# A change to a kernel

A Trainium2 kernel in raw Bass. Each change is traced through the code before it is run; then its result is given, and at the end why.

## The inputs

From the reference program:

~~~python
kernel_name = 'mk_decoder_preln_d1_seqx_r4_b1fb13'
~~~

The reference program's inputs, by name, type and shape:

~~~text
x: float32 [16, 128, 512]
ctx_2048: float32 [16, 128, 512]
mask_BxS2_ik0: int32 [16, 128]
L0_attn_Wqkv: float32 [512, 1536]
L0_attn_bqkv: float32 [1536]
L0_attn_Wo: float32 [512, 512]
L0_attn_bo: float32 [512]
L0_xattn_Wq: float32 [512, 512]
L0_xattn_bq: float32 [512]
L0_xattn_Wk: float32 [512, 512]
L0_xattn_bk: float32 [512]
L0_xattn_Wv: float32 [512, 512]
L0_xattn_bv: float32 [512]
L0_xattn_Wo: float32 [512, 512]
L0_xattn_bo: float32 [512]
L0_xattn_ln_gamma: float32 [512]
L0_xattn_ln_beta: float32 [512]
L0_xattn_residual_scale: float32 []
L0_ffn_gate_weight: float32 [64, 512]
L0_ffn_Wg: float32 [64, 352, 512]
L0_ffn_Wu: float32 [64, 352, 512]
L0_ffn_Wd: float32 [64, 512, 352]
L0_ffn_Sg: float32 [704, 512]
L0_ffn_Su: float32 [704, 512]
L0_ffn_Sd: float32 [512, 704]
~~~

## The kernel

This version passes the check below. Parts that the changes do not touch are left out, as marked.

~~~python
import concourse.bass as bass
from concourse import mybir
import math
from contextlib import ExitStack
F32 = mybir.dt.float32
F32R = mybir.dt.float32r
BF16 = mybir.dt.bfloat16
I32 = mybir.dt.int32
U32 = mybir.dt.uint32
ALU = mybir.AluOpType
ACT = mybir.ActivationFunctionType
AX = mybir.AxisListType.X
P = 128
BATCH, SEQ, H = 16, 128, 512
T = BATCH * SEQ
KC = H // P
NH, HD = 16, 32
HPC = P // HD
SCALE = float(HD) ** -0.5
LN_EPS = 1e-5
LANES = 2
E, TOPK, GROUPS, TOPG = 64, 6, 8, 3
GSIZE = E // GROUPS
CAP = 192
SLOTS = E * CAP
NEG = -10000.0
# ... lines 27 to 32 stand in the diff
    pe.matmul(out, al, bh, start=first, stop=False)
    pe.matmul(out, ah, bl, start=False, stop=False)
    return pe.matmul(out, ah, bh, start=False, stop=last)
def transpose4(pe, bank, src, ident):
    for c in range(KC):
        ins = pe.transpose(bank[:, c * P:(c + 1) * P], src[:, c * P:(c + 1) * P], ident)
# ... lines 39 to 42 left out
def weight_pieces(w_in, others):
    pieces = []
    for t, srcs in enumerate([w_in] + [[w] for w in others]):
        at = 0
        for src in srcs:
# ... lines 48 to 52 left out
class Steps:
    def __init__(self, eng, sem):
        self.eng, self.sem, self.n = eng, sem, 0
    def link(self, ins):
        self.n += 1
        ins.then_inc(self.sem, 1)
        self.eng.wait_ge(self.sem, self.n)
XQ = 4
# ... lines 61 to 77 left out
def self_phase(nc, x_in, pieces, bqkv, bo, out_x, stage, ident, ahead):
    with ExitStack() as ctx:
        def sb(name, shape, dt=F32):
            return ctx.enter_context(nc.sbuf_tensor("s_" + name, shape, dt))
        def pb(name):
            return ctx.enter_context(nc.psum_tensor("s_" + name, [P, 512], F32))
        sems = []
        def sem(name):
            sems.append(nc.alloc_semaphore("s_" + name))
            return sems[-1]
        def ring(make, name, n, *a):
            return [make(f"{name}{b}", *a) for b in range(n)]
        proj_use, ex_use = self_uses()
        W = XQ * P
# ... lines 92 to 94 left out
        bias_v = sb("bias_v", [P, H])
        bias_out = sb("bias_out", [P, H])
        minus_half = sb("minus_half", [P, 1])
        eps = sb("eps", [P, 1])
        mark = sb("mark", [P, 1])
# ... lines 100 to 116 left out
        attn = sb("attn", [P, H])
        aT = [sb("aT_hi", [P, KC, P], F32R), sb("aT_lo", [P, KC, P], F32R)]
        xr = ring(sb, "xr", 2, [P, H])
        xb = ring(sb, "xb", 2, [P, H])
# ... lines 121 to 124 left out
        s_vec = sem("vec_loaded")
        s_const = sem("const_ready")
        s_ident = sem("ident_ready")
        s_stage = [sem(f"stage_loaded{n}") for n in range(STAGES)]
# ... lines 129 to 136 left out
        s_pj = sem("projection_in_psum")
# ... lines 138 to 148 left out
        s_ah = sem("attnT_hi_ready")
        s_al = sem("attnT_lo_ready")
        s_xb = sem("residual_ready")
        s_st = ring(sem, "x1_stored", 2)
        s_dve, s_pool = sem("dve_step"), sem("pool_step")
# ... lines 154 to 159 left out
        def filled(use):
            return proj_use[use] + 1
# ... lines 162 to 170 left out
        def _(sp):
# ... lines 172 to 175 left out
            def load_w(n):
                if n >= STAGES:
                    sp.wait_ge(s_lo, n - STAGES + 1)
                src, (_, _, _, m) = pieces[n]
                sp.dma_start(stage[:, n % STAGES, 0:m], src).then_inc(s_stage[n % STAGES], 16)
# ... lines 181 to 217 left out
        def _(pool):
# ... lines 219 to 239 left out
            def attn_lo(t):
                pool.wait_ge(s_ah, t + 1)
                if t:
                    pool.wait_ge(s_pj, filled(("o", t - 1)))
                pool.tensor_tensor(aT[1][:].rearrange("p c s -> p (c s)"), attn[:],
                                   aT[0][:].rearrange("p c s -> p (c s)").bitcast(F32), ALU.subtract).then_inc(s_al, 1)
# ... lines 246 to 262 left out
        def _(act):
            act.dma_start(bias_qk[:], bqkv[0:2 * H].rearrange("(c p) -> p c", p=P),
                          allow_slow_non_contiguous=True).then_inc(s_vec, 16)
            act.dma_start(bias_v[:], bqkv[2 * H:3 * H].partition_broadcast(P)).then_inc(s_vec, 16)
            act.dma_start(bias_out[:], bo.partition_broadcast(P)).then_inc(s_vec, 16)
            def split_hi(n):
                (hi, _), m = split_piece(n)
                act.wait_ge(s_stage[n % STAGES], 16 * (n // STAGES + 1))
                act.activation(hi, stage[:, n % STAGES, 0:m], ACT.Copy).then_inc(s_hi, 1)
            def x_hi(t):
                act.wait_ge(s_xt, t + 1)
                act.activation(xT[t // XQ % 2][0][:, :, t % XQ * P:(t % XQ + 1) * P],
                               ex[ex_of(t)][:].rearrange("p (k s) -> p k s", k=KC), ACT.Copy).then_inc(s_xh, 1)
# ... lines 276 to 339 left out
        def _(dve):
            chain = Steps(dve, s_dve)
            link = chain.link
            def split_lo(n):
                (hi, lo), m = split_piece(n)
                dve.wait_ge(s_hi, n + 1)
                dve.tensor_tensor(lo, stage[:, n % STAGES, 0:m], hi.bitcast(F32), ALU.subtract).then_inc(s_lo, 1)
            def norm_stats(t):
                dve.wait_ge(s_x[t % 3], 16 * (t // 3 + 1))
                link(dve.bn_stats(stats[t % 2][:], x_sb[t % 3][:]))
                dve.memset(scratch[:], 0.0)
                dve.bn_aggr(mv[t % 2][:], stats[t % 2][:]).then_inc(s_var, 1)
# ... lines 352 to 357 left out
            def x_lo(t):
                cols = slice(t % XQ * P, (t % XQ + 1) * P)
                hi, lo = xT[t // XQ % 2]
                b = ex_of(t)
                dve.wait_ge(s_xh, t + 1)
                dve.tensor_tensor(lo[:, :, cols], ex[b][:].rearrange("p (k s) -> p k s", k=KC), hi[:, :, cols].bitcast(F32),
                                  ALU.subtract).then_inc(s_er[b], 1)
# ... lines 365 to 442 left out
        def _(pe):
# ... lines 444 to 451 left out
            def turn_x(t):
                pe.wait_ge(s_xn, t + 1)
                transpose4(pe, exchange(ex_of(t), ("x", t)), xn[t % 2], ident[:]).then_inc(s_xt, 1)
            def project_qk(q, i):
                out = fill(("qk", q, i))
                hi, lo = xT[q % 2]
                cols = slice(i * P, (i + 1) * P)
# ... lines 459 to 461 left out
                ins.then_inc(s_pj, 1)
            def project_v(t):
# ... lines 464 to 466 left out
                cols = slice(2 * H, 3 * H)
# ... lines 468 to 470 left out
                ins.then_inc(s_pj, 1)
            def project_out(t):
                out = fill(("o", t))
                pe.wait_ge(s_al, t + 1)
# ... lines 475 to 477 left out
                ins.then_inc(s_pj, 1)
# ... lines 479 to 526 left out
            for t in range(BATCH):
                q, r = divmod(t, XQ)
                more = q + 1 < QUADS
                if more and r == 0:
                    for b in range(2):
                        last = XQ * (q + 2) - 2 + b
                        pe.wait_ge(s_er[ex_of(last)], exchanged(ex_of(last), ("x", last)))
# ... lines 534 to 544 left out
                if t + 2 * XQ < BATCH:
                    turn_x(t + 2 * XQ)
                if t:
                    if t == 1:
                        pe.wait_ge(s_lo, 4 * KC)
                    project_out(t - 1)
# ... lines 551 to 558 stand in the diff
    n = q + 1
    if n >= QUADS:
# ... lines 561 to 570 left out
def cross_context(t):
    q, r = divmod(t, XQ)
    if q + 2 >= QUADS:
        return []
# ... lines 575 to 581 stand in the diff
    for t in range(BATCH + DRAIN):
        units = cross_units(t)
# ... lines 584 to 588 left out
        if 1 <= t <= BATCH:
            proj += [("o", t - 1)]
# ... lines 591 to 597 stand in the diff
        if t < BATCH:
            ex[0] += [("pv", t)]
            ex[1] += [("sum", t)]
    return {u: n for n, u in enumerate(proj)}, [{u: n for n, u in enumerate(e)} for e in ex]
def cross_phase(nc, x_in, ctx_in, pieces, vecs, out_x, stage, loaded_before, route, ident):
    with ExitStack() as ctx:
        def sb(name, shape, dt=F32):
            return ctx.enter_context(nc.sbuf_tensor("c_" + name, shape, dt))
        def pb(name):
            return ctx.enter_context(nc.psum_tensor("c_" + name, [P, 512], F32))
        sems = []
        def sem(name):
            sems.append(nc.alloc_semaphore("c_" + name))
            return sems[-1]
        def ring(make, name, n, *a):
            return [make(f"{name}{b}", *a) for b in range(n)]
        proj_use, ex_use = cross_uses()
# ... lines 615 to 620 stand in the diff
        wo = [sb("wo_hi", [P, KC, H], F32R), sb("wo_lo", [P, KC, H], F32R)]
        gate = [sb("gate_hi", [P, KC, E], F32R), sb("gate_lo", [P, KC, E], F32R)]
        bias_q = sb("bias_q", [P, KC])
        bias_k = sb("bias_k", [P, KC])
        bias_v = sb("bias_v", [P, H])
        bias_out = sb("bias_out", [P, H])
# ... lines 627 to 633 stand in the diff
        scratch = sb("scratch", [P, 1])
        imask = sb("imask", [P, BATCH], I32)
        attend = sb("attend", [P, BATCH])
        not_bias = sb("not_bias", [P, BATCH])
# ... lines 638 to 641 left out
        before_me = sb("before_me", [P, P], BF16)
        all_ones = sb("all_ones", [P, P], BF16)
        diag_pos = sb("diag_pos", [P, P], BF16)
# ... lines 645 to 652 left out
        ctx_sb = ring(sb, "ctx", 2, [P, H])
        xT = [sb("xT_hi", [P, KC, W], F32R), sb("xT_lo", [P, KC, W], F32R)]
        cT = [sb("cT_hi", [P, KC, W], F32R), sb("cT_lo", [P, KC, W], F32R)]
# ... lines 656 to 661 left out
        attn = sb("attn", [P, H])
        aT = [sb("aT_hi", [P, KC, P], F32R), sb("aT_lo", [P, KC, P], F32R)]
        xb = ring(sb, "xb", 2, [P, H])
        x3 = ring(sb, "x3", 2, [P, H])
        stats2 = sb("dstats", [P, 6])
        mv2 = sb("dmv", [P, 2])
        fac = sb("fac", [P, 1])
        stats3 = sb("fstats", [P, 6])
# ... lines 670 to 716 stand in the diff
        s_sc, s_exp, s_clip = sem("scores_in_psum"), sem("exp_ready"), sem("scores_bounded")
        s_sum, s_rinv, s_rb = sem("sums_in_psum"), sem("rinv_ready"), sem("rinv_in_psum")
        s_pv, s_ah, s_al = sem("pv_in_psum"), sem("attnT_hi_ready"), sem("attnT_lo_ready")
        s_xb = sem("residual_ready")
        s_var2, s_fac, s_x3 = sem("delta_var_ready"), sem("delta_factor_ready"), sem("x3_ready")
        s_var3, s_rstd3, s_xf = sem("x3_var_ready"), sem("x3_rstd_ready"), sem("xf_ready")
        s_st, s_stf = ring(sem, "x3_stored", 2), ring(sem, "xf_stored", 2)
# ... lines 724 to 726 left out
        s_ws, s_zero, s_sct = sem("write_slots_ready"), sem("table_cleared"), sem("tokens_scattered")
        s_last, s_lst = sem("last_tokens_ready"), sem("last_tokens_stored")
        s_dve, s_pool = sem("dve_step"), sem("pool_step")
# ... lines 730 to 735 left out
        def filled(use):
            return proj_use[use] + 1
        def emptied(use):
            return proj_use[use] // 2 + 1
        def exchanged(b, use):
# ... lines 741 to 746 stand in the diff
        @block.sync
        def _(sp):
            def load_x(m):
                if m >= XR:
# ... lines 751 to 761 stand in the diff
                sp.wait_ge(s_lo, n - STAGES + 1)
                src, (_, _, _, m) = pieces[n]
                sp.dma_start(stage[:, n % STAGES, 0:m], src).then_inc(s_stage[n % STAGES], 16)
            def store(t):
                sp.wait_ge(s_x3, t + 1)
# ... lines 767 to 786 stand in the diff
            load_xr(0)
# ... lines 788 to 799 left out
            sp.wait_ge(s_sct, 16 * TOPK * BATCH)
            table = route["table"][0:SLOTS, :].rearrange("(e c) o -> e (c o)", c=CAP)
            sp.dma_start(table[:, CAP - 1:CAP], last_tok[:], allow_slow_non_contiguous=True).then_inc(s_lst, 16)
# ... lines 803 to 807 left out
        def _(pool):
            chain = Steps(pool, s_pool)
            lk = chain.link
            lk(pool.memset(minus_half[:], -0.5))
            lk(pool.memset(eps[:], LN_EPS))
            def inv_std(m):
                pool.wait_ge(s_var, m + 1)
                lk(pool.tensor_tensor(rstd[m % XR][:], mv[m % XR][:, 1:2], eps[:], ALU.add))
                pool.tensor_tensor(rstd[m % XR][:], rstd[m % XR][:], minus_half[:], ALU.pow).then_inc(s_rstd, 1)
            def context_lo(m):
                cols = slice(m % XQ * P, (m % XQ + 1) * P)
# ... lines 819 to 848 stand in the diff
                                            ).then_inc(s_sct, 16)
            def constants():
                lk(pool.memset(pick[:], 0.0))
                lk(pool.affine_select(out=pick[:], in_=pick[:], pattern=[[-1, KC], [1, HD]],
# ... lines 853 to 861 left out
                lk(pool.memset(all_ones[:], 1.0))
                lk(pool.affine_select(out=before_me[:], in_=all_ones[:], pattern=[[1, P]],
                                      compare_op=ALU.is_gt, fill=0.0, base=0, channel_multiplier=-1))
                lk(pool.iota(diag_pos[:], pattern=[[1, P]], base=1, channel_multiplier=0,
# ... lines 866 to 872 stand in the diff
                lk(pool.iota(token[:], pattern=[[P, BATCH]], base=0, channel_multiplier=1,
                             allow_small_or_imprecise_dtypes=True))
                lk(pool.iota(dump[:], pattern=[[P * TOPK, BATCH], [1, TOPK]], base=SLOTS,
                             channel_multiplier=TOPK, allow_small_or_imprecise_dtypes=True))
                lk(pool.iota(tbase[:], pattern=[[P, BATCH]], base=-1, channel_multiplier=0,
# ... lines 878 to 920 stand in the diff
                    act.wait_ge(loaded_before, 16 * before)
                else:
                    act.wait_ge(s_stage[n % STAGES], 16 * (n // STAGES))
# ... lines 924 to 933 stand in the diff
                act.wait_ge(s_xt, m + 1)
                if m >= XQ:
                    act.wait_ge(s_pj, filled(("q", m // XQ - 1, KC - 1)))
                act.activation(xT[0][:, :, cols], ex[1][:].rearrange("p (k s) -> p k s", k=KC), ACT.Copy).then_inc(s_xh, 1)
            def unit_out(use):
# ... lines 939 to 941 left out
                act.wait_ge(s_pj, filled(use))
# ... lines 943 to 946 left out
                dst, b, scale = (qT, bias_q, SCALE) if kind == "q" else (kT[q % 2], bias_k, 1.0)
                act.activation(dst[:, i, :], pj[bank_of(use)][:], ACT.Identity, bias=b[:, i:i + 1],
                               scale=scale).then_inc(s_pr[bank_of(use)], 1)
            def exps(t, j):
                act.wait_ge(s_clip, HPC * t + j + 1)
                act.activation(prT[:, j, :, :], prT[:, j, :, :], ACT.Exp,
                               scale=attend[:, t:t + 1], bias=not_bias[:, t:t + 1]).then_inc(s_exp, 1)
# ... lines 954 to 958 left out
            def attn_hi(t):
                act.wait_ge(s_er[0], exchanged(0, ("pv", t)))
                if t:
                    act.wait_ge(s_pj, filled(("o", t - 1)))
                act.activation(aT[0][:].rearrange("p c s -> p (c s)"), attn[:], ACT.Copy).then_inc(s_ah, 1)
# ... lines 964 to 968 left out
            def route_exp(t):
                g = group_of(t)
                act.wait_ge(s_lm, t + 1)
                if g >= 2:
# ... lines 973 to 999 stand in the diff
                late = [u for u in (cross_units(t - 1)[2:3] if t else []) if u[0] == "q" and u[2] == 0]
# ... lines 1001 to 1033 left out
        def _(dve):
            chain = Steps(dve, s_dve)
            link = chain.link
            def step_aside():
                dve.memset(scratch[:], 0.0)
            def split_lo(n):
# ... lines 1040 to 1045 stand in the diff
                step_aside()
                dve.bn_aggr(mv[m % XR][:], stats[m % XR][:]).then_inc(s_var, 1)
            def normed(m):
                dve.wait_ge(s_rstd, m + 1)
                dve.tensor_scalar(x_sb[m % XR][:], x_sb[m % XR][:], mv[m % XR][:, 0:1], rstd[m % XR][:, 0:1], ALU.subtract,
                                  ALU.mult).then_inc(s_xn, 1)
            def x_lo(m):
                cols = slice(m % XQ * P, (m % XQ + 1) * P)
                dve.wait_ge(s_xh, m + 1)
                dve.tensor_tensor(xT[1][:, :, cols], ex[1][:].rearrange("p (k s) -> p k s", k=KC),
                                  xT[0][:, :, cols].bitcast(F32), ALU.subtract).then_inc(s_er[1], 1)
            def unit_out(use):
                if use[0] != "v":
                    return
                t = use[1]
                dve.wait_ge(s_pj, filled(use))
                if t >= VR:
                    dve.wait_ge(s_pv, t - VR + 1)
                dve.tensor_tensor(v_sb[t % VR][:], pj[bank_of(use)][:], bias_v[:], ALU.add).then_inc(s_pr[bank_of(use)], 1)
# ... lines 1065 to 1070 left out
            def row_sums(t):
# ... lines 1072 to 1074 left out
                dve.reciprocal(rinv[:], ex[1][:, 0:P]).then_inc(s_er[1], 1)
            def attn_out(t):
                dve.wait_ge(s_pv, t + 1)
                dve.wait_ge(s_er[1], exchanged(1, ("rb", t)))
                if t:
                    dve.wait_ge(s_al, t)
                dve.tensor_tensor(attn[:], ex[0][:], rb[:], ALU.mult).then_inc(s_er[0], 1)
            def output(t):
                use = ("o", t)
                dve.wait_ge(s_pj, filled(use))
                dve.tensor_tensor(dlt, pj[bank_of(use)][:], bias_out[:], ALU.add).then_inc(s_pr[bank_of(use)], 1)
# ... lines 1086 to 1088 left out
                dve.bn_aggr(mv2[:], stats2[:]).then_inc(s_var2, 1)
            def delta(t):
                dve.wait_ge(s_fac, t + 1)
# ... lines 1092 to 1095 left out
                dve.scalar_tensor_tensor(x3[t % 2][:], dlt, fac[:, 0:1], xb[t % 2][:], ALU.mult, ALU.add).then_inc(s_x3, 1)
# ... lines 1097 to 1100 left out
            def final_norm(t):
                dve.wait_ge(s_rstd3, t + 1)
                if t >= 2:
                    dve.wait_ge(s_stf[t % 2], 16 * (t // 2))
                    dve.wait_ge(s_ft, t - 1)
                dve.tensor_scalar(xf[t % 2], x3[t % 2][:], mv3[:, 0:1], rstd3[:, 0:1], ALU.subtract,
                                  ALU.mult).then_inc(s_xf, 1)
            def final_lo(t):
                dve.wait_ge(s_fh, t + 1)
                dve.tensor_tensor(fT[1][:], ex[0][:].rearrange("p (k s) -> p k s", k=KC), fT[0][:].bitcast(F32),
                                  ALU.subtract).then_inc(s_er[0], 1)
# ... lines 1112 to 1141 left out
            def choose_experts(g):
# ... lines 1143 to 1154 left out
                dve.tensor_copy(route["weight"][:, a * TOPK:b * TOPK].rearrange("p (t k) -> p t k", k=TOPK),
                                top[:, 0:n, 0:TOPK])
                for i in range(n):
                    ins = dve.tensor_tensor(onehot[:, i * TOPK * E:(i + 1) * TOPK * E].rearrange("p (k e) -> p k e", k=TOPK),
                                            iota64[:].unsqueeze(1).broadcast_to([P, TOPK, E]),
                                            tidf[:, i, 0:TOPK].unsqueeze(2).broadcast_to([P, TOPK, E]), ALU.is_equal)
# ... lines 1161 to 1167 stand in the diff
                a, b = CROSS_GROUPS[g]
                n = b - a
                cols = slice(a * TOPK, b * TOPK)
                m = slice(0, n * TOPK)
# ... lines 1172 to 1176 left out
                dve.tensor_tensor(count[:], ex[1][:, n * E:(n + 1) * E], count[:], ALU.add).then_inc(s_er[1], 1)
# ... lines 1178 to 1186 left out
                link(dve.scalar_tensor_tensor(slotf[:, m].rearrange("p (t k) -> p t k", k=TOPK), tidf[:, 0:n, 0:TOPK],
                                              float(CAP), posm[:, m].rearrange("p (t k) -> p t k", k=TOPK),
                                              ALU.mult, ALU.add))
                dve.tensor_reduce(lnew[:], lpos[:, 0:n], AX, ALU.max)
                dve.tensor_copy(route["slot"][:, cols], slotf[:, m])
                link(dve.tensor_tensor(posm[:, m], dump[:, cols], slotf[:, m], ALU.subtract))
# ... lines 1193 to 1230 stand in the diff
                ahead = cross_fresh(t + 1)
                if t < BATCH:
                    bounded(t, 0)
                    bounded(t, 1)
                if 1 <= t <= BATCH:
                    attn_out(t - 1)
# ... lines 1237 to 1247 stand in the diff
                    x_lo(m)
                for u in units[1:2]:
                    unit_out(u)
                for m in fresh[1:2]:
                    x_lo(m)
# ... lines 1253 to 1255 left out
                    normed(m)
                if 1 <= t <= BATCH:
# ... lines 1258 to 1275 stand in the diff
                    row_sums(t)
            dve.tensor_copy(last_tok[:], last_tok[:]).then_inc(s_last, 1)
        @block.tensor
        def _(pe):
# ... lines 1280 to 1287 left out
            def unit(use):
                out = fill(use)
                if use[0] == "v":
                    t = use[1]
                    toks = slice(t % XQ * P, (t % XQ + 1) * P)
                    for k in range(KC):
                        ins = matmul3(pe, out, (cT[0][:, k, toks], cT[1][:, k, toks]), (wv[0][:, k, :], wv[1][:, k, :]),
                                      k == 0, k == KC - 1)
                else:
                    kind, q, i = use
                    w, x = (wq, xT) if kind == "q" else (wk, cT)
# ... lines 1299 to 1305 stand in the diff
                                      k == 0, k == KC - 1)
                ins.then_inc(s_pj, 1)
            def turn_x(m):
                pe.wait_ge(s_xn, m + 1)
                transpose4(pe, exchange(1, ("x", m)), x_sb[m % XR], ident[:]).then_inc(s_xt, 1)
# ... lines 1311 to 1348 left out
            def project_out(t):
                out = fill(("o", t))
                pe.wait_ge(s_al, t + 1)
# ... lines 1352 to 1354 left out
                ins.then_inc(s_pj, 1)
# ... lines 1356 to 1365 left out
            def positions(g):
                a, b = CROSS_GROUPS[g]
                n = b - a
# ... lines 1369 to 1390 stand in the diff
            pe.wait_ge(s_const, 1)
            for t in range(BATCH + DRAIN):
# ... lines 1393 to 1408 left out
                if 1 <= t <= BATCH:
                    if t == 1:
                        pe.wait_ge(s_lo, len(pieces))
                    project_out(t - 1)
# ... lines 1413 to 1419 stand in the diff
                if t < BATCH:
                    sums(t)
# ... lines 1422 to 1431 left out
def expert_phase(nc, wg_in, wu_in, wd_in, xf, table, y_out, ident, shared_in, shared_raw, shared_loaded):
    turns = E // 2
    with ExitStack() as ctx:
        def sb(name, shape, dt=F32):
            return ctx.enter_context(nc.sbuf_tensor("e_" + name, shape, dt))
        def pb(name):
            return ctx.enter_context(nc.psum_tensor("e_" + name, [P, 512], F32))
        sems = []
        def sem(name):
            sems.append(nc.alloc_semaphore("e_" + name))
            return sems[-1]
# ... lines 1443 to 1490 left out
        def before(g, b, n):
# ... lines 1492 to 1585 left out
        def _(act):
# ... lines 1587 to 1613 left out
            def x_hi(g, b):
                for p in range(2 * b, 2 * b + 2):
                    n, bank, at, m = XP[p]
                    act.wait_ge(s_t, COLS * g + n)
                    to = sum(XP[q][3] for q in range(p))
                    act.activation(xT[:, 0, :, to:to + m], tr[bank][:].rearrange("p (k s) -> p k s", k=KC)[:, :, at:at + m],
                                   ACT.Copy).then_inc(s_th, 1)
# ... lines 1621 to 1625 left out
            def half(g, b, last):
# ... lines 1627 to 1662 left out
        def _(dve):
# ... lines 1664 to 1683 left out
            def x_lo(g, b):
                for p in range(2 * b, 2 * b + 2):
                    _, bank, at, m = XP[p]
                    dve.wait_ge(s_th, XPN * g + p + 1)
                    to = sum(XP[q][3] for q in range(p))
                    dve.tensor_tensor(xT[:, 1, :, to:to + m], tr[bank][:].rearrange("p (k s) -> p k s", k=KC)[:, :, at:at + m],
                                      xT[:, 0, :, to:to + m].bitcast(F32), ALU.subtract).then_inc(s_tl, 1)
# ... lines 1691 to 1695 left out
            def half(g, b, last):
# ... lines 1697 to 1788 left out
def shared_phase(nc, raw, loaded, xf, x3, y_in, out, weight, slot, ident):
    quads = BATCH // QT
    with ExitStack() as ctx:
        def sb(name, shape, dt=F32):
            return ctx.enter_context(nc.sbuf_tensor("h_" + name, shape, dt))
        def pb(name):
            return ctx.enter_context(nc.psum_tensor("h_" + name, [P, 512], F32))
        sems = []
        def sem(name):
            sems.append(nc.alloc_semaphore("h_" + name))
            return sems[-1]
# ... lines 1800 to 1831 left out
        pieces = []
# ... lines 1833 to 1894 left out
        def _(act):
# ... lines 1896 to 1898 left out
            def x_hi(q):
                for t in range(QT):
                    act.wait_ge(s_t, QT * q + t + 1)
                    act.activation(xT[0][:, :, t * P:(t + 1) * P], tr[t % 2][:].rearrange("p (k s) -> p k s", k=KC),
                                   ACT.Copy).then_inc(s_th, 1)
# ... lines 1904 to 1924 left out
        def _(dve):
            def split_weights(a, b):
                for n in range(a, b):
                    src, dst = pieces[n]
                    dve.wait_ge(s_wh, n + 1)
                    dve.tensor_tensor(dst[1], src, dst[0].bitcast(F32), ALU.subtract).then_inc(s_wl, 1)
            def x_lo(q):
                for t in range(QT):
                    cols = slice(t * P, (t + 1) * P)
                    dve.wait_ge(s_th, QT * q + t + 1)
                    dve.tensor_tensor(xT[1][:, :, cols], tr[t % 2][:].rearrange("p (k s) -> p k s", k=KC),
                                      xT[0][:, :, cols].bitcast(F32), ALU.subtract).then_inc(s_tl, 1)
# ... lines 1937 to 2042 left out
def build(nc, a, out):
    with ExitStack() as ctx:
# ... lines 2045 to 2056 left out
        with nc.sbuf_tensor("stage", [P, STAGES, H], F32) as stage:
# ... lines 2058 to 2084 left out
~~~

## The check

Each version is built for the chip and then run in the instruction-level simulator with its race detector on. The run must end, and the outputs must be finite and agree with the reference within bounds. A version can fail by a data race, a semaphore race, a deadlock, NaN or inf, wrong values, a read of memory that it has not written, or a refusal by the build. The simulator fills memory that was never written with NaN and refuses most reads of bytes that still belong to an earlier tile.

## Change 1, to the kernel above

~~~diff
--- before.py
+++ after.py
@@ -27,6 +27,7 @@
 STAGES = 6
 CLIP = 50.0
 PROB_EPS = 1e-8
+RS_MIN = 1e-24
 RES_MAX = 0.3
 def matmul3(pe, out, a, b, first, last):
     (ah, al), (bh, bl) = a, b
@@ -551,8 +552,8 @@
                 rinv_T(t)
                 attend_v(t)
             project_out(BATCH - 1)
-CROSS_GROUPS = ((0, 4), (4, 8), (8, 11), (11, 14), (14, 15), (15, 16))
-SCATTER_STEP = (7, 8, 9, 10, 11, 12, 13, 14, 14, 15, 15, 16, 16, 16, 17, 18)
+CROSS_GROUPS = ((0, 2), (2, 4), (4, 6), (6, 8), (8, 10), (10, 12), (12, 14), (14, 15), (15, 16))
+PAIR = 2
 DRAIN = 3
 def cross_units(t):
     q, r = divmod(t, XQ)
@@ -575,7 +576,14 @@
     return [XQ * (q + 2) + s for s in ((), (), (0, 1), (2, 3))[r]]
 def group_steps(g):
     last = CROSS_GROUPS[g][1] - 1
-    return (last + 2, last + 3, last + 4) if g < 3 else (last + 2, last + 2, last + 3)
+    return last + 2, last + 3
+def scatters(t, late):
+    if t >= BATCH:
+        return {16: [(12, 0, 6), (13, 0, 6)], 17: [(14, 0, 6)], 18: [(15, 0, 6)]}[t] if late else \
+            [(11, 3, 6)] if t == BATCH else []
+    half = 2 * (t - 4) + int(late) - 1
+    tile, part = divmod(half, 2)
+    return [(tile, 3 * part, 3 * part + 3)] if half >= 0 else []
 def cross_uses():
     proj = [("k", 0, i) for i in range(KC)] + [("v", t) for t in range(XQ)] + [("q", 0, i) for i in range(KC)]
     ex = [[], [("x", m) for m in range(XQ)]]
@@ -591,7 +599,7 @@
         if 2 <= t < BATCH + 2:
             ex[1] += [("lg", t - 2)]
         for g in range(len(CROSS_GROUPS)):
-            if group_steps(g)[2] == t:
+            if group_steps(g)[1] == t:
                 ex[0] += [("last", g)]
                 ex[1] += [("pos", g)]
         proj += units[2:3]
@@ -615,6 +623,7 @@
         W = XQ * P
         NG = len(CROSS_GROUPS)
         VR, XR = 6, 3
+        CR = 4
         wk = [sb("wk_hi", [P, KC, H], F32R), sb("wk_lo", [P, KC, H], F32R)]
         wv = [sb("wv_hi", [P, KC, H], F32R), sb("wv_lo", [P, KC, H], F32R)]
         wq = [sb("wq_hi", [P, KC, H], F32R), sb("wq_lo", [P, KC, H], F32R)]
@@ -627,7 +636,7 @@
         gamma = sb("gamma", [P, H])
         beta = sb("beta", [P, H])
         rs = sb("rs", [P, 1])
-        rs2 = sb("rs2", [P, 1])
+        eps_rs = sb("eps_rs", [P, 1])
         minus_half = sb("minus_half", [P, 1])
         eps = sb("eps", [P, 1])
         mark = sb("mark", [P, 1])
@@ -670,47 +679,49 @@
         mv3 = sb("fmv", [P, 2])
         rstd3 = sb("rstd3", [P, 1])
         fT = [sb("xfT_hi", [P, KC, P], F32R), sb("xfT_lo", [P, KC, P], F32R)]
-        onehot = stage[:, 0:3, :].rearrange("p a b -> p (a b)")
+        onehot = stage[:, 0:2, :].rearrange("p a b -> p (a b)")
         xf = [stage[:, 3, :], stage[:, 4, :]]
         dlt = stage[:, 5, :]
         lneg = sb("lneg", [P, BATCH])
         lsum = sb("lsum", [P, BATCH])
-        prob = ring(sb, "prob", 2, [P, XQ, E])
-        gmax = sb("gmax", [P, XQ, GROUPS])
-        gtop = sb("gtop", [P, XQ, 8])
-        gidx = sb("gidx", [P, XQ, 8], U32)
-        gidf = sb("gidf", [P, XQ, 8])
-        gone = sb("gone", [P, XQ, TOPG, GROUPS])
-        gmask = sb("gmask", [P, XQ, GROUPS])
-        top = sb("top", [P, XQ, 8])
-        tidx = sb("tidx", [P, XQ, 8], U32)
-        tidf = sb("tidf", [P, XQ, 8])
-        chosen = sb("chosen", [P, XQ + 1, E], BF16)
-        posn = sb("posn", [P, XQ, E])
+        prob = ring(sb, "prob", 2, [P, PAIR, E])
+        gmax = sb("gmax", [P, PAIR, GROUPS])
+        gtop = sb("gtop", [P, PAIR, 8])
+        gidx = sb("gidx", [P, PAIR, 8], U32)
+        gidf = sb("gidf", [P, PAIR, 8])
+        gone = sb("gone", [P, PAIR, TOPG, GROUPS])
+        gmask = sb("gmask", [P, PAIR, GROUPS])
+        top = sb("top", [P, PAIR, 8])
+        tidx = sb("tidx", [P, PAIR, 8], U32)
+        tidf = sb("tidf", [P, PAIR, 8])
+        chosen = sb("chosen", [P, PAIR + 1, E], BF16)
+        posn = sb("posn", [P, PAIR, E])
         count = sb("count", [P, E])
-        posk = sb("posk", [P, XQ * TOPK])
-        over = sb("over", [P, XQ * TOPK])
-        posm = sb("posm", [P, XQ * TOPK])
-        slotf = sb("slotf", [P, XQ * TOPK])
+        posk = sb("posk", [P, PAIR * TOPK])
+        over = sb("over", [P, PAIR * TOPK])
+        posm = sb("posm", [P, PAIR * TOPK])
+        slotf = sb("slotf", [P, PAIR * TOPK])
         wslot = sb("wslot", [P, BATCH * TOPK], U32)
-        lmax = sb("lmax", [E, XQ])
-        lpos = sb("lpos", [E, XQ])
+        lmax = sb("lmax", [E, PAIR])
+        lpos = sb("lpos", [E, PAIR])
         lnew = sb("lnew", [E, 1])
         last_tok = sb("last_tok", [E, 1])
         pj = ring(pb, "pj", 2)
         sc = ring(pb, "sc", HPC)
         ex = ring(pb, "ex", 2)
         s_vec, s_mask = sem("vec_loaded"), sem("mask_loaded")
+        s_bk, s_bq, s_bv = sem("bias_k_loaded"), sem("bias_q_loaded"), sem("bias_v_loaded")
+        s_bqs = sem("bias_q_scaled")
         s_const = sem("const_ready")
         s_stage = [sem(f"stage_loaded{n}") for n in range(STAGES)]
         s_hi, s_lo = sem("weight_hi"), sem("weight_lo")
         s_att = sem("attend_ready")
         s_x = ring(sem, "x_loaded", XR)
-        s_c = ring(sem, "ctx_loaded", 2)
+        s_c = ring(sem, "ctx_loaded", CR)
         s_xr = ring(sem, "xr_loaded", 2)
         s_var, s_rstd, s_xn = sem("var_ready"), sem("rstd_ready"), sem("xn_ready")
         s_xt, s_xh, s_xl = sem("xnT_in_psum"), sem("xT_hi_ready"), sem("xT_lo_ready")
-        s_ch, s_cl = sem("ctx_hi_ready"), sem("ctx_lo_ready")
+        s_ch, s_cl, s_cd = sem("ctx_hi_ready"), sem("ctx_lo_ready"), sem("ctx_lo_ready_early")
         s_pj = sem("projection_in_psum")
         s_pr = ring(sem, "projection_read", 2)
         s_er = ring(sem, "exchange_read", 2)
@@ -741,6 +752,10 @@
             return ex_use[b][use] + 1
         def group_of(t):
             return [g for g, (a, b) in enumerate(CROSS_GROUPS) if a <= t < b][0]
+        def context_count(m):
+            return (m + 1) // 2 if m < CR else m - 1
+        def ctx_at(m):
+            return xb[m % 2][:] if 2 <= m < CR else ctx_sb[m % 2][:]
         before = STAGES
         ctx.callback(end_phase, nc, sems)
         block = ctx.enter_context(nc.Block())
@@ -751,11 +766,17 @@
                     sp.wait_ge(s_xt, m - XR + 1)
                 sp.dma_start(x_sb[m % XR][:], x_in[m * P:(m + 1) * P, :]).then_inc(s_x[m % XR], 16)
             def load_ctx(m):
-                if m >= 2:
-                    sp.wait_ge(s_cl, m - 1)
-                sp.dma_start(ctx_sb[m % 2][:], ctx_in[m * P:(m + 1) * P, :]).then_inc(s_c[m % 2], 16)
+                if m == CR:
+                    sp.wait_ge(s_cd, 1)
+                elif m > CR:
+                    sp.wait_ge(s_cl, context_count(m - 2))
+                sp.dma_start(ctx_at(m), ctx_in[m * P:(m + 1) * P, :]).then_inc(s_c[m if m < CR else m % 2], 16)
             def load_xr(t):
-                if t >= 2:
+                if t == 0:
+                    sp.wait_ge(s_cd, 2)
+                elif t == 1:
+                    sp.wait_ge(s_cl, context_count(3))
+                else:
                     sp.wait_ge(s_x3, t - 1)
                 sp.dma_start(xb[t % 2][:], x_in[t * P:(t + 1) * P, :]).then_inc(s_xr[t % 2], 16)
             def load_w(n):
@@ -767,20 +788,31 @@
                 sp.dma_start(out_x[t * P:(t + 1) * P, :], x3[t % 2][:]).then_inc(s_st[t % 2], 16)
                 sp.wait_ge(s_xf, t + 1)
                 sp.dma_start(route["xf"][t * P:(t + 1) * P, :], xf[t % 2]).then_inc(s_stf[t % 2], 16)
-            load_ctx(0)
-            load_ctx(1)
+            for m in range(CR):
+                load_ctx(m)
+            sp.dma_start(bias_k[:], vecs[1].rearrange("(c p) -> p c", p=P),
+                         allow_slow_non_contiguous=True).then_inc(s_bk, 16)
             for m in range(XR):
                 load_x(m)
+            for n in range(before, 2 * KC):
+                load_w(n)
+            sp.dma_start(bias_q[:], vecs[0].rearrange("(c p) -> p c", p=P),
+                         allow_slow_non_contiguous=True).then_inc(s_bq, 16)
+            sp.dma_start(bias_v[:], vecs[2].partition_broadcast(P)).then_inc(s_bv, 16)
             sp.dma_start(imask[:], route["mask"]).then_inc(s_mask, 16)
-            load_ctx(2)
-            load_ctx(3)
-            for n in range(before, 3 * KC):
+            for n in range(2 * KC, 3 * KC):
                 load_w(n)
+            for src, dst in zip(vecs[3:], (bias_out, gamma, beta, rs)):
+                sp.dma_start(dst[:], src.partition_broadcast(P)).then_inc(s_vec, 16)
             load_x(XR)
-            for n in range(3 * KC, len(pieces)):
+            load_ctx(XQ)
+            load_ctx(XQ + 1)
+            for n in range(3 * KC, 3 * KC + STAGES):
                 load_w(n)
-            for m in range(XQ, 2 * XQ):
-                load_ctx(m)
+            load_ctx(XQ + 2)
+            load_ctx(XQ + 3)
+            for n in range(3 * KC + STAGES, len(pieces)):
+                load_w(n)
             load_x(XQ)
             load_x(XQ + 1)
             load_x(XQ + 2)
@@ -819,30 +851,22 @@
                 pool.wait_ge(s_ch, m + 1)
                 if m >= XQ:
                     pool.wait_ge(s_pj, filled(("v", m - XQ)))
-                pool.tensor_tensor(cT[1][:, :, cols], ctx_sb[m % 2][:].rearrange("p (k s) -> p k s", k=KC),
+                pool.tensor_tensor(cT[1][:, :, cols], ctx_at(m).rearrange("p (k s) -> p k s", k=KC),
                                    cT[0][:, :, cols].bitcast(F32), ALU.subtract).then_inc(s_cl, 1)
             def residual(t):
                 pool.wait_ge(s_xr[t % 2], 16 * (t // 2 + 1))
                 pool.tensor_tensor(xb[t % 2][:], xb[t % 2][:], beta[:], ALU.add).then_inc(s_xb, 1)
-            def attn_lo(t):
-                pool.wait_ge(s_ah, t + 1)
-                if t:
-                    pool.wait_ge(s_pj, filled(("o", t - 1)))
-                pool.tensor_tensor(aT[1][:].rearrange("p c s -> p (c s)"), attn[:],
-                                   aT[0][:].rearrange("p c s -> p (c s)").bitcast(F32), ALU.subtract).then_inc(s_al, 1)
             def delta_factor(t):
                 pool.wait_ge(s_var2, t + 1)
-                lk(pool.tensor_tensor(fac[:], mv2[:, 1:2], rs2[:], ALU.mult))
-                lk(pool.tensor_tensor(fac[:], fac[:], eps[:], ALU.add))
-                lk(pool.tensor_tensor(fac[:], fac[:], minus_half[:], ALU.pow))
-                pool.tensor_tensor(fac[:], fac[:], rs[:], ALU.mult).then_inc(s_fac, 1)
+                lk(pool.tensor_tensor(fac[:], mv2[:, 1:2], eps_rs[:], ALU.add))
+                pool.tensor_tensor(fac[:], fac[:], minus_half[:], ALU.pow).then_inc(s_fac, 1)
             def final_rstd(t):
                 pool.wait_ge(s_var3, t + 1)
                 lk(pool.tensor_tensor(rstd3[:], mv3[:, 1:2], eps[:], ALU.add))
                 pool.tensor_tensor(rstd3[:], rstd3[:], minus_half[:], ALU.pow).then_inc(s_rstd3, 1)
-            def scatter(t):
+            def scatter(t, k0, k1):
                 pool.wait_ge(s_ws, group_of(t) + 1)
-                for k in range(TOPK):
+                for k in range(k0, k1):
                     at = t * TOPK + k
                     pool.indirect_dma_start(out=route["table"], in_=token[:, t:t + 1], in_offset=None,
                                             out_offset=bass.IndirectOffsetOnAxis(ap=wslot[:, at:at + 1], axis=0)
@@ -866,7 +890,7 @@
                              allow_small_or_imprecise_dtypes=True))
                 lk(pool.affine_select(out=diag_pos[:], in_=diag_pos[:], pattern=[[1, P]],
                                       compare_op=ALU.is_equal, fill=0.0, base=0, channel_multiplier=-1))
-                lk(pool.memset(chosen[:, XQ, :], 0.0))
+                lk(pool.memset(chosen[:, PAIR, :], 0.0))
                 lk(pool.memset(count[:], 0.0))
                 lk(pool.memset(last_tok[:], 0.0))
                 lk(pool.memset(zero_row[:], 0.0))
@@ -878,43 +902,40 @@
                              allow_small_or_imprecise_dtypes=True))
                 table = route["table"][0:SLOTS, :].rearrange("(e c) o -> e (c o)", c=CAP)
                 pool.dma_start(table, zero_row[:]).then_inc(s_zero, 16)
+                pool.wait_ge(s_vec, 16 * len(vecs[3:]))
                 lk(pool.tensor_scalar(rs[:], rs[:], 0.0, RES_MAX, ALU.max, ALU.min))
-                lk(pool.tensor_tensor(rs2[:], rs[:], rs[:], ALU.mult))
-                pool.memset(mark[:], 0.0).then_inc(s_const, 1)
-            pool.wait_ge(s_vec, 16 * len(vecs))
-            lk(pool.tensor_scalar(bias_q[:], bias_q[:], SCALE, None, ALU.mult))
+                lk(pool.tensor_tensor(rs[:], rs[:], rs[:], ALU.mult))
+                pool.tensor_scalar(rs[:], rs[:], RS_MIN, None, ALU.max).then_inc(s_const, 1)
+            pool.wait_ge(s_bq, 16)
+            pool.tensor_scalar(bias_q[:], bias_q[:], SCALE, None, ALU.mult).then_inc(s_bqs, 1)
+            context_lo(1)
+            context_lo(3)
             for m in range(XQ):
-                context_lo(m)
                 inv_std(m)
             constants()
             for m in range(XQ, 2 * XQ):
                 context_lo(m)
             inv_std(XQ)
             for t in range(BATCH + DRAIN):
-                if 1 <= t <= BATCH:
-                    attn_lo(t - 1)
-                for m in cross_context(t):
-                    context_lo(m)
+                for b, k0, k1 in scatters(t, False):
+                    if t == 4:
+                        pool.wait_ge(s_zero, 16)
+                    scatter(b, k0, k1)
                 if t < BATCH:
                     residual(t)
                     for m in cross_fresh(t + 1):
                         inv_std(m)
+                for m in cross_context(t):
+                    context_lo(m)
                 if 1 <= t <= BATCH:
                     delta_factor(t - 1)
                     final_rstd(t - 1)
-                if t == min(SCATTER_STEP):
-                    pool.wait_ge(s_zero, 16)
-                for b in range(BATCH):
-                    if SCATTER_STEP[b] == t:
-                        scatter(b)
+                for b, k0, k1 in scatters(t, True):
+                    if t == 4:
+                        pool.wait_ge(s_zero, 16)
+                    scatter(b, k0, k1)
         @block.scalar
         def _(act):
-            act.dma_start(bias_k[:], vecs[1].rearrange("(c p) -> p c", p=P),
-                          allow_slow_non_contiguous=True).then_inc(s_vec, 16)
-            act.dma_start(bias_q[:], vecs[0].rearrange("(c p) -> p c", p=P),
-                          allow_slow_non_contiguous=True).then_inc(s_vec, 16)
-            for src, dst in zip(vecs[2:], (bias_v, bias_out, gamma, beta, rs)):
-                act.dma_start(dst[:], src.partition_broadcast(P)).then_inc(s_vec, 16)
             def split_hi(n):
                 (hi, _), m = split_piece(n)
                 if n < before:
@@ -924,10 +945,10 @@
                 act.activation(hi, stage[:, n % STAGES, 0:m], ACT.Copy).then_inc(s_hi, 1)
             def context_hi(m):
                 cols = slice(m % XQ * P, (m % XQ + 1) * P)
-                act.wait_ge(s_c[m % 2], 16 * (m // 2 + 1))
+                act.wait_ge(s_c[m if m < CR else m % 2], 16 if m < CR else 16 * (m // 2))
                 if m >= XQ:
                     act.wait_ge(s_pj, filled(("v", m - XQ)))
-                act.activation(cT[0][:, :, cols], ctx_sb[m % 2][:].rearrange("p (k s) -> p k s", k=KC),
+                act.activation(cT[0][:, :, cols], ctx_at(m).rearrange("p (k s) -> p k s", k=KC),
                                ACT.Copy).then_inc(s_ch, 1)
             def x_hi(m):
                 cols = slice(m % XQ * P, (m % XQ + 1) * P)
@@ -973,27 +994,26 @@
                     act.wait_ge(s_choice, g - 1)
                 act.activation(prob[g % 2][:, t - CROSS_GROUPS[g][0], :], ex[1][:, 0:E], ACT.Exp, bias=lneg[:, t:t + 1],
                                accum_out=lsum[:, t:t + 1]).then_inc(s_er[1], 1)
-            context_hi(0)
-            context_hi(1)
             for n in range(KC):
                 split_hi(n)
-            context_hi(2)
-            context_hi(3)
+            for m in range(CR):
+                context_hi(m)
             for n in range(KC, 2 * KC):
                 split_hi(n)
-            act.wait_ge(s_vec, 16 * len(vecs))
+            act.wait_ge(s_bk, 16)
             for i in range(KC):
                 unit_out(("k", 0, i))
-                x_hi(i)
             for n in range(2 * KC, 3 * KC):
                 split_hi(n)
-            for n in range(3 * KC, len(pieces)):
-                split_hi(n)
-            act.wait_ge(s_pool, 3)
             for m in range(XQ):
+                x_hi(m)
                 context_hi(XQ + m)
+            act.wait_ge(s_bqs, 1)
             for i in range(KC):
                 unit_out(("q", 0, i))
+                split_hi(3 * KC + i)
+            for n in range(4 * KC, len(pieces)):
+                split_hi(n)
             act.wait_ge(s_att, 1)
             for t in range(BATCH + DRAIN):
                 units = cross_units(t)
@@ -1040,6 +1060,23 @@
                 (hi, lo), m = split_piece(n)
                 dve.wait_ge(s_hi, n + 1)
                 dve.tensor_tensor(lo, stage[:, n % STAGES, 0:m], hi.bitcast(F32), ALU.subtract).then_inc(s_lo, 1)
+            def context_lo(m):
+                cols = slice(m * P, (m + 1) * P)
+                dve.wait_ge(s_ch, m + 1)
+                dve.tensor_tensor(cT[1][:, :, cols], ctx_at(m).rearrange("p (k s) -> p k s", k=KC),
+                                  cT[0][:, :, cols].bitcast(F32), ALU.subtract).then_inc(s_cd, 1)
+            def attn_lo(t):
+                dve.wait_ge(s_ah, t + 1)
+                dve.tensor_tensor(aT[1][:].rearrange("p c s -> p (c s)"), attn[:],
+                                  aT[0][:].rearrange("p c s -> p (c s)").bitcast(F32), ALU.subtract).then_inc(s_al, 1)
+            def small_constants():
+                dve.wait_ge(s_mask, 16)
+                link(dve.tensor_scalar(attend[:], imask[:], 0.5, None, ALU.is_gt))
+                dve.tensor_scalar(not_bias[:], attend[:], 1.0, CLIP, ALU.subtract, ALU.mult).then_inc(s_att, 1)
+            def delta_eps():
+                dve.wait_ge(s_const, 1)
+                link(dve.reciprocal(eps_rs[:], rs[:]))
+                link(dve.tensor_scalar(eps_rs[:], eps_rs[:], LN_EPS, None, ALU.mult))
             def norm_stats(m):
                 dve.wait_ge(s_x[m % XR], 16 * (m // XR + 1))
                 link(dve.bn_stats(stats[m % XR][:], x_sb[m % XR][:]))
@@ -1161,7 +1198,7 @@
                 link(ins)
                 with nc.allow_low_precision(reason="zeros and a single one are summed"):
                     for i in range(n):
-                        ins = dve.tensor_reduce(chosen[:, XQ - n + i, :], onehot[:, i * TOPK * E:(i + 1) * TOPK * E].rearrange(
+                        ins = dve.tensor_reduce(chosen[:, PAIR - n + i, :], onehot[:, i * TOPK * E:(i + 1) * TOPK * E].rearrange(
                             "p (k e) -> p e k", k=TOPK), AX, ALU.add)
                     ins.then_inc(s_choice, 1)
             def place_tokens(g):
@@ -1193,38 +1230,35 @@
                 dve.tensor_tensor(last_tok[:], last_tok[:], lnew[:], ALU.max)
                 link(dve.tensor_tensor(posm[:, m], posm[:, m], over[:, m], ALU.mult))
                 dve.tensor_tensor(wslot[:, cols], slotf[:, m], posm[:, m], ALU.add).then_inc(s_ws, 1)
+            for n in range(KC):
+                split_lo(n)
+            context_lo(0)
+            context_lo(2)
+            for n in range(KC, 2 * KC):
+                split_lo(n)
             norm_stats(0)
             norm_stats(1)
-            for n in range(KC):
-                split_lo(n)
+            norm_stats(2)
             normed(0)
-            norm_stats(2)
             normed(1)
-            for n in range(KC, 2 * KC):
+            small_constants()
+            for n in range(2 * KC, 3 * KC):
                 split_lo(n)
             normed(2)
-            for m in range(XQ):
-                x_lo(m)
-                if m == 0:
-                    norm_stats(3)
-                if m == 1:
+            norm_stats(3)
+            dve.wait_ge(s_bv, 16)
+            for t in range(XQ):
+                unit_out(("v", t))
+                x_lo(t)
+                if t == 0:
                     normed(3)
-            dve.wait_ge(s_mask, 16)
-            link(dve.tensor_scalar(attend[:], imask[:], 0.5, None, ALU.is_gt))
-            dve.tensor_scalar(not_bias[:], attend[:], 1.0, CLIP, ALU.subtract, ALU.mult).then_inc(s_att, 1)
-            for n in range(2 * KC, 3 * KC):
-                split_lo(n)
-            for t in range(2):
-                unit_out(("v", t))
             for n in range(3 * KC, 4 * KC):
                 split_lo(n)
-            for t in range(2, XQ):
-                unit_out(("v", t))
             for n in range(4 * KC, len(pieces)):
                 split_lo(n)
             norm_stats(XQ)
             normed(XQ)
-            dve.wait_ge(s_const, 1)
+            delta_eps()
             for t in range(BATCH + DRAIN):
                 units = cross_units(t)
                 fresh = cross_fresh(t)
@@ -1237,11 +1271,12 @@
                 if t < BATCH:
                     bounded(t, 2)
                     bounded(t, 3)
+                if 1 <= t <= BATCH:
+                    attn_lo(t - 1)
+                if 2 <= t < BATCH + 2:
+                    final_norm(t - 2)
                 for u in units[0:1]:
                     unit_out(u)
-                for g in range(NG):
-                    if group_steps(g)[1] == t and group_steps(g)[0] < t:
-                        choose_experts(g)
                 for m in ahead:
                     norm_stats(m)
                 for m in fresh[0:1]:
@@ -1258,18 +1293,15 @@
                     output(t - 1)
                 if 2 <= t < BATCH + 2:
                     route_max(t - 2)
-                if 1 <= t <= BATCH:
-                    delta(t - 1)
                 for g in range(NG):
-                    if group_steps(g)[2] == t:
+                    if group_steps(g)[1] == t:
                         place_tokens(g)
                 for g in range(NG):
                     if group_steps(g)[0] == t:
                         rank_experts(g)
-                        if group_steps(g)[1] == t:
-                            choose_experts(g)
+                        choose_experts(g)
                 if 1 <= t <= BATCH:
-                    final_norm(t - 1)
+                    delta(t - 1)
                 for u in units[2:3]:
                     unit_out(u)
                 if t < BATCH:
@@ -1299,7 +1331,8 @@
                     if kind == "q":
                         pe.wait_ge(s_er[1], exchanged(1, ("x", XQ * q + XQ - 1)))
                     else:
-                        pe.wait_ge(s_cl, XQ * (q + 1))
+                        pe.wait_ge(s_cl, context_count(XQ * q + XQ - 1))
+                        pe.wait_ge(s_cd, 2)
                     cols = slice(i * P, (i + 1) * P)
                     for k in range(KC):
                         ins = matmul3(pe, out, (w[0][:, k, cols], w[1][:, k, cols]), (x[0][:, k, :], x[1][:, k, :]),
@@ -1369,22 +1402,22 @@
                 pe.wait_ge(s_choice, g + 1)
                 out = exchange(0, ("last", g))
                 for i in range(n):
-                    pe.matmul(out[0:E, i * P:(i + 1) * P], chosen[:, XQ - n + i, :], diag_pos[:], start=True, stop=True)
+                    pe.matmul(out[0:E, i * P:(i + 1) * P], chosen[:, PAIR - n + i, :], diag_pos[:], start=True, stop=True)
                 out = exchange(1, ("pos", g))
-                pe.matmul(out[:, 0:(n + 1) * E], before_me[:], chosen[:, XQ - n:XQ + 1, :].rearrange("p t e -> p (t e)"),
+                pe.matmul(out[:, 0:(n + 1) * E], before_me[:], chosen[:, PAIR - n:PAIR + 1, :].rearrange("p t e -> p (t e)"),
                           start=True, stop=False)
                 for i in range(n):
                     ins = pe.matmul(out[:, (i + 1) * E:(n + 1) * E].rearrange("p (t e) -> p t e", e=E), all_ones[:],
-                                    chosen[:, XQ - n + i, :].unsqueeze(1).broadcast_to([P, n - i, E]), start=False,
+                                    chosen[:, PAIR - n + i, :].unsqueeze(1).broadcast_to([P, n - i, E]), start=False,
                                     stop=i == n - 1)
                 ins.then_inc(s_pos, 1)
             pe.wait_ge(s_lo, KC)
             for i in range(KC):
                 unit(("k", 0, i))
-                turn_x(i)
             pe.wait_ge(s_lo, 2 * KC)
             for t in range(XQ):
                 unit(("v", t))
+                turn_x(t)
             pe.wait_ge(s_lo, 3 * KC)
             for i in range(KC):
                 unit(("q", 0, i))
@@ -1413,7 +1446,7 @@
                 if 2 <= t < BATCH + 2:
                     logits(t - 2)
                 for g in range(NG):
-                    if group_steps(g)[2] == t:
+                    if group_steps(g)[1] == t:
                         positions(g)
                 for u in units[2:3]:
                     unit(u)
~~~

### Trace

1. Hunks in order.
- `RS_MIN`, nine `CROSS_GROUPS`, `PAIR`, two-valued `group_steps`, and `scatters(t, late)`.
- `CR = 4`; `rs2` becomes `eps_rs`; `onehot` shrinks to stage slots 0 and 1; routing tiles shrink to PAIR.
- New `s_bk, s_bq, s_bv, s_bqs, s_cd` and four `s_c`; `context_count` and `ctx_at` put contexts 2 and 3 in `xb`.
- SP prologue reordered, with the bias DMAs moved there from ACT.
- Pool: `attn_lo` removed, shorter `delta_factor`, new `rs` chain, moved contexts, split scatters.
- ACT and DVE prologues reordered. DVE gains `context_lo`, `attn_lo`, `small_constants`, `delta_eps`; `final_norm(t - 2)` and `delta` move.
- PE: `turn_x` moves beside the v units, k waits on two counts, positions at `group_steps(g)[1]`.

2. Context counters. Pool handles 1, 3, 4, 5...; `context_count` gives m=1→1, 3→2, 4→3, 5→4, 7→6, which match the increments of `s_cl`. DVE handles 0 and 2 on `s_cd`. `load_ctx(4)` reuses `ctx_sb[0]` after `s_cd` 1, and that subtract itself followed `s_ch` 1, so both readers of context 0 are finished. `load_ctx(5)` waits for `s_cl` 2, past context 1. `load_ctx(6)` waits for 3, which is context 4. Loaded counts: m=4 waits for 32 on `s_c[0]`, after loads 0 and 4; m=6 waits for 48.

3. Does `load_xr` overwrite borrowed `xb`? `load_xr(0)` waits `s_cd` 2 (context 2 done, its ACT read included through `s_ch` 3). `load_xr(1)` waits `s_cl` 2, so context 3 is finished. Both tiles are [P,H], so shapes agree. The first k unit waits `context_count(3)`=2 and `s_cd` 2, covering all four low halves. For quad 1 the count is 6, again all contexts through 7.

4. Biases. `s_vec` now has four DMAs and Pool waits for 64, the full sum. `bias_k` has its own 16 before ACT's k reads; `bias_q` goes s_bq → Pool scale → `s_bqs` → ACT; `bias_v` is behind `dve.wait_ge(s_bv, 16)`. `beta` is read by Pool after its own `s_vec` wait, and `bias_out` by DVE after `s_const`. The removed `act.wait_ge(s_pool, 3)` guarded only the scaled bias, now covered by `s_bqs`.

5. Prologue deadlock? SP loads weights 6 and 7 at `s_lo` 1 and 2, and 8..11 at 3..6; DVE's first eight splits satisfy these. ACT splits 0..3, makes contexts 0..3, splits 4..7, drains the k units, then splits 8..11. DVE norms 0 and 1 need Pool's `inv_std`, reached after contexts 1 and 3. DVE's `norm_stats(3)` needs `load_x(3)`, which waits `s_xt` 1; PE reaches `turn_x(0)` after v0. Bank 0 for v0 is freed by ACT's k2 read and `normed(0)` is earlier, so it proceeds. DVE then reads v0, ACT makes x_hi(0), and `x_lo(0)` frees `ex[1]` for turn 1.

6. Later SP loads: weights 12..17 need `s_lo` 7..12, available before DVE waits on `norm_stats(3)`. `load_ctx(6)` needs Pool context 4, after `inv_std(3)` and constants; ACT makes its hi after `x_hi(0)` once v0 is filled. ACT's context_hi(6) then gets its load. Weights 18 and 19 need `s_lo` 13 and 14, reached after q outputs begin. Is index 17 valid? The body of `weight_pieces` is partly left out. PE waits 3*KC before q, 4*KC starts the gate, and the gate has KC rows of tiles, consistent with 20 pieces; the exact total is not printed. Use order k, v, q and x 0..3 agrees with `cross_uses`.

7. `attn_lo` on DVE lost the explicit `s_pj` wait. Could it overwrite `aT[1]` while PE reads it? It waits `s_ah` t+1, and ACT's `attn_hi(t)` waits `filled(("o", t - 1))` first. The read of `attn` just written on DVE is a same-engine RAW, which the Trainium skill's VectorE page says DRAIN does not protect. The route `s_er[0]` → ACT → `s_ah` supplies the completion wait. The next `attn_out` waits `s_al`. Whether ACT puts something needing a later DVE instruction before `attn_hi` is in left-out lines.

8. Factor. rs becomes max(clip², 1e-24) and `eps_rs` = 1e-5/rs², at most 1e19. Then (var + eps/rs²)^-0.5 = rs/sqrt(rs²·var + eps), the old value. At rs=0 it is about 3e-10, harmless and finite. Both writes of `eps_rs` are linked before the main loop and hence before `s_var2`. Pool links the `rs` stages; the last carries `s_const`.

9. `final_norm(t - 2)`. It needs `s_rstd3` t-1, which Pool gives in step t-1 after `delta(t - 2)`. It precedes `delta(t - 1)`, so `mv3` still holds the right tile, and Pool overwrites `rstd3` only after the next `s_var3`. Its own store and transpose waits keep `xf` safe. Last trip t=17 handles tile 15. `dlt` in slot 5 survives place and rank: `onehot` needs 2·6·64=768 of 1024 elements in slots 0 and 1. SP's store now completes one DVE step later; the SP loop order is left out, while `xb` and `x_sb` rings leave loads ahead.

10. Groups. Group 0: rank and choose at step 3, place at 4. Group 6: 15, 16; group 7: 16, 17; group 8: 17, 18. Place precedes rank on DVE, so at 16 `tidf` is read for group 6 before group 7 replaces it, and `s_pos` has ended PE's read of `chosen`. PE and `cross_uses` use the same index 1. The `prob` ring waits for the choice of g-2, steps earlier. With n=1, `chosen[:, 1:3]` is one tile plus the zero row, as required.

11. Scatters. t=4 early half=-1, empty; late half=0 gives (0,0,3), after `s_zero`. t=5 gives (0,3,6) and (1,0,3). t=15 ends at (11,0,3), t=16 starts (11,3,6), then 12 and 13; 17 and 18 give 14 and 15. All 96 go out, matching `16 * TOPK * BATCH`. Tile 2 goes late at 6, where group 1 is placed; tile 12 at 16, where group 6 is placed. Place precedes `delta(t - 1)` on DVE, and Pool's late scatter follows `final_rstd`, so no cycle forms.

12. Pool's `context_lo` still precedes `delta_factor`. It needs ACT and PE v work. DVE outputs and routing precede `delta`, so a v unit awaiting the o bank is freed without the factor.

13. Nothing printed fails. The riskiest new access is DVE writing `aT[1]`, closed by `act.wait_ge(s_pj, filled(("o", t - 1)))` before `s_ah`. Remaining doubt is a queue cycle in left-out ACT or SP loop lines. The forecast is a pass.

Verdict before the run: it passes the check (chance of passing: 79 in 100).

### Result

The version passed the check. It also gave the right result on a Trainium2 chip.

## Why change 1 passed

A near version deadlocked:

~~~text
DeadlockException: Deadlock detected!
simulate(): machine quiescent with 49 timeline(s) still parked — deadlock:
  core 0 I-4038: parked on SemWait { wait: SyncWait { sync_type: semaphore, id: 115, ant_name: Some("c_weight_lo"), wait_mode: sem_ge_imm, wait_value: Some(13), wait_reg: None }, receive_overhead_ns: 0 }
  core 0 I-4269: parked on SemWait { wait: SyncWait { sync_type: semaphore, id: 132, ant_name: Some("c_ctx_hi_ready"), wait_mode: sem_ge_imm, wait_value: Some(5), wait_reg: None }, receive_overhead_ns: 8 }
[cut]
~~~

From that version to this one:

~~~diff
--- before.py
+++ after.py
@@ -806,8 +806,12 @@
                 sp.dma_start(dst[:], src.partition_broadcast(P)).then_inc(s_vec, 16)
             load_x(XR)
-            for n in range(3 * KC, len(pieces)):
+            load_ctx(XQ)
+            load_ctx(XQ + 1)
+            for n in range(3 * KC, 3 * KC + STAGES):
                 load_w(n)
-            for m in range(XQ, 2 * XQ):
-                load_ctx(m)
+            load_ctx(XQ + 2)
+            load_ctx(XQ + 3)
+            for n in range(3 * KC + STAGES, len(pieces)):
+                load_w(n)
             load_x(XQ)
             load_x(XQ + 1)
~~~

The place most exposed to a break was SP's prologue order. ACT runs `context_hi(XQ + m)` before `split_hi(3 * KC + i)`, so piece 12 cannot be split until contexts 4 to 7 have arrived. SP's `load_w` waits for `n - STAGES + 1`.

With `for n in range(3 * KC, 3 * KC + STAGES):`, SP stops at piece 17, which needs `s_lo` 12. Pieces 0 to 11 supply that: ACT makes their high halves before its context loop, and DVE's low halves do not wait for that loop. Contexts 4 and 5 are queued before these loads and 6 and 7 after them; only then come the pieces from 18 on.

The near version issued all remaining weights first. `load_w(18)` waited for `c_weight_lo` 13, exactly the value in the message. The 13th increment needs `split_hi(12)`, behind ACT's `context_hi(4)`, whose load stood behind `load_w(18)` on SP. The second parked wait, `c_ctx_hi_ready` 5, matches Pool's `context_lo(4)`. The message prints no engine names, so tying the ids to SP and Pool is likely; the values fit.

The rule comes from the code: a DMA queued behind a blocking wait on SP cannot supply the work that would meet that wait.

The trace in hindsight. The forecast was right. Step 6 decided it: pieces 12 to 17 need `s_lo` 7 to 12, `load_ctx(6)` needs only Pool's context 4, and pieces 18 and 19 need 13 and 14. It did not spell out the cycle that the other order makes, and step 13 named `aT[1]` as the riskiest access instead. The doubt of step 13 about a cycle in left-out ACT or SP lines is settled by the pass, as are the lines before `attn_hi` in step 7 and SP's loop order in step 9. The piece total in step 6 stays unprinted; the near version's wait for 13 shows only that piece 18 exists.

To carry over. When a change moves activation loads and weight loads on one DMA-issuing queue, compute each ring wait's value and check that the consumer producing that count does not first need a load queued later. Here the limit was the last piece whose wait is met by splits done before the context work.
